# A change to a kernel

A Trainium2 kernel in raw Bass. Each change is traced through the code before it is run; then its result is given, and at the end why.

## The inputs

From the reference program:

~~~python
kernel_name = 'mk_flamingo_gated_d1_seqx_r8_6d6b5d'
~~~

The reference program's inputs, by name, type and shape:

~~~text
x: float32 [4, 256, 256]
ctx_1024: float32 [4, 256, 128]
g_xattn: float32 [1]
g_ffn: float32 [1]
L0_xattn_Wq: float32 [128, 128]
L0_xattn_bq: float32 [128]
L0_xattn_Wk: float32 [128, 128]
L0_xattn_bk: float32 [128]
L0_ffn_rw1: float32 [256, 128]
L0_ffn_rw2: float32 [128, 8]
L0_ffn_w1: float32 [8, 256, 1024]
L0_ffn_b1: float32 [8, 1024]
L0_ffn_w2: float32 [8, 1024, 256]
L0_ffn_b2: float32 [8, 256]
~~~

## The kernel

This version passes the check below. Parts that the changes do not touch are left out, as marked.

~~~python
import concourse.bass as bass
from concourse import mybir
from contextlib import ExitStack
P = 128
B, L, D = 4, 256, 256
C = 128
TOK = B * L
T = TOK // P
N_EXP, HID, TOPK = 8, 1024, 2
DC = D // P
HC = HID // P
RH = 128
EPS = 1e-5
BLOCKS = (TOPK * TOK + N_EXP + N_EXP * (P - 1)) // P
# ... lines 15 to 22 stand in the diff
QW = D * HID // P // 2
RING = 6
PIECE = 256
CAT = 2 * N_EXP + 1
PARTS_A, PARTS_B = (0, 0, 0, 1, 1, 2), (0, 1, 2, 0, 1, 0)
KCAT = len(PARTS_A) * CAT
# ... lines 29 to 37 left out
C_END = C_DUM + N_EXP
C_TILE = C_END + N_EXP
C_PART = C_TILE + T
C_ALL = C_PART + 3
def flamingo_moe_kernel(nc, x, x_turned, ctx_turned, first, rw1, rw2, w1, b1_turned, w2, b2, consts, out):
    F32, F16, BF16, I32 = mybir.dt.float32, mybir.dt.float16, mybir.dt.bfloat16, mybir.dt.int32
    ALU = mybir.AluOpType
    ACT = mybir.ActivationFunctionType
    X = mybir.AxisListType.X
    ctx = ExitStack()
    with ctx:
        def sb(name, shape, dt):
            return ctx.enter_context(nc.sbuf_tensor(name, shape, dt))
# ... lines 51 to 58 stand in the diff
        w1_hi, w1_lo = [w[:, :, :].rearrange("p (e q) n -> p e q n", q=QPE) for w in (w_hi, w_lo)]
        w2_hi, w2_lo = [w[:, :, :].rearrange("p (e j q) (c n) -> p e j (q c) n", j=2, q=2, n=D) for w in (w_hi, w_lo)]
        stage = sb("stage", [P, RING, QW], F32)
# ... lines 62 to 66 left out
        w1_words = [w[:, :, :].bitcast(mybir.dt.int32).rearrange("p (e q) n -> p e (q n)", q=QPE) for w in (w_hi, w_lo)]
        FETCH_SLOT = QUARTERS % RING
# ... lines 69 to 76 stand in the diff
        cf = sb("cf", [P, T, C], F32)
        cfT = sb("cfT", [P, TOK], F32)
        qT = sb("qT", [P, TOK], F32)
        kT = sb("kT", [P, TOK], F32)
        prob = sb("prob", [P, 2, 2, L], F32)
# ... lines 82 to 87 left out
        lnx_flat = lnx[:, :, :].rearrange("p t n -> p (t n)")
# ... lines 89 to 101 left out
        cb = sb("cb", [KCAT, D], F32)
# ... lines 103 to 118 left out
        iota16 = sb("iota16", [P, P], F16)
        col0 = sb("col0", [P, P], F16)
        te = [P, T, N_EXP]
        TE = T * N_EXP
# ... lines 123 to 135 left out
        REST = BLOCKS - N_EXP
        oh_first = oh[:, 0:TOPK * TE].rearrange("p (k t e) -> p k t e", k=TOPK, t=T)
        oh_rest = lnx_flat[:, 6 * D:7 * D].bitcast(F16)[:, 0:TOPK * T * REST].rearrange("p (k n) -> p k n", n=REST)
        Etok = sb("Etok", [P, TOPK, T, N_EXP], F16)
        ltok = sb("ltok", [P, TOPK, T], F32)
        ohr = prob[:, :, :, :].rearrange("p a b n -> p (a b n)").bitcast(F16).rearrange(
            "p (k n) -> p k n", n=P)
        eb = sb("eb", [P, BLOCKS], I32)
        used_i = sb("used_i", [P, 3], I32)
# ... lines 145 to 151 stand in the diff
        held_v = sb("held_v", [P, 1], F32)
# ... lines 153 to 174 stand in the diff
        h_hi = cf[:, :, :].rearrange("p t n -> p (t n)").bitcast(F16).rearrange(
            "p (u c n) -> p u c n", u=2, c=HC)
# ... lines 177 to 184 stand in the diff
        scratch = bank[6]
        lg2, sc, dlg2 = [scratch[:, TE * n:TE * n + TE].rearrange("p (t e) -> p t e", t=T) for n in range(3)]
        at = 3 * TE
        pick = scratch[:, at:at + TOPK * T].rearrange("p (k t) -> p k t", k=TOPK)
        slot, r_i = [scratch[:, at + n * TOPK * T:at + (n + 1) * TOPK * T].bitcast(I32) for n in (1, 2)]
        r_f = scratch[:, at + 3 * TOPK * T:at + 4 * TOPK * T]
# ... lines 191 to 197 stand in the diff
        thr = cst[:, C_THR:C_THR + N_EXP]
        eend = cst[:, C_END:C_END + N_EXP]
# ... lines 200 to 206 stand in the diff
        in_xT = [sem("in_xT0"), sem("in_xT1")]
        in_x = [sem("in_x0"), sem("in_x1")]
        in_router, in_bias = sem("in_router"), sem("in_bias")
        in_w = [sem(f"in_w{r}") for r in range(RING)]
        in_late = [sem(f"in_late{r}") for r in range(RING)]
        hi_ready, lo_pool, lo_dve = sem("hi_ready"), sem("lo_pool"), sem("lo_dve")
# ... lines 213 to 220 left out
        mixed, x2_ready, xn_ready = sem("mixed"), sem("x2_ready"), sem("xn_ready")
# ... lines 222 to 224 left out
        choice_ready, counted, onehot_ready, rest_ready, codes_done, index_ready, eb_ready = [
            sem(n) for n in ("choice_ready", "counted", "onehot_ready", "rest_ready", "codes_done", "index_ready",
                             "eb_ready")]
        yidx_ready = sem("yidx_ready")
        elg_ready, hh_ready, hi_pool = sem("elg_ready"), sem("hh_ready"), sem("hi_pool")
        w1_fetched = [sem("w1_fetched0"), sem("w1_fetched1")]
# ... lines 231 to 249 stand in the diff
            if RING <= q < 2 * RING:
                return in_late[q - RING], 16
            return in_w[q % RING], 16 * (q // RING + (q < RING))
        def homes_free(engine, q):
            if q >= FIRST_LATE_HOME:
                wait_weights(engine, 2 * RING - 1)
# ... lines 256 to 263 left out
        def wait_weights(engine, q):
            for dve in (False, True):
                mine = [k for k in range(q + 1) if by_dve(k) == dve]
                if mine:
                    engine.wait_ge(*low_done(mine[-1]))
        FIRST_DEV, SECOND_DEV = (1, 3), (2, 4, 5, 6)
        JN = BLOCKS // 2
        LEAST = (TOPK * TOK + N_EXP + P - 1) // P
        LEAST_LAST, LEAST_ODD = (LEAST - 1) // 2, LEAST // 2
        def count(engine, col, least, most):
            return engine.value_load(used_i[0:1, col:col + 1], min_val=0, max_val=most - least) + least
        def last_pair(engine):
            return count(engine, 0, LEAST_LAST, JN - 1)
        def odd_blocks(engine):
# ... lines 278 to 284 stand in the diff
        def static(i):
            return isinstance(i, int) and i < NS
        def xg_slot(i, u):
            return i % 4 if static(i) else u
# ... lines 289 to 303 stand in the diff
            return gathered[u], 8 * (i - u) - 16
        block = ctx.enter_context(nc.Block())
        @block.sync
        def _(sp):
# ... lines 308 to 316 left out
            sp.dma_start(cst[:, :], consts).then_inc(in_cst, 16)
            for q in range(QUARTERS):
                if q >= 2 * RING:
                    before = q - RING if q >= 3 * RING else q - 2 * RING
# ... lines 321 to 326 stand in the diff
                    src = w1[e, P * half:P * half + P, :]
# ... lines 328 to 331 left out
                sp.dma_start(dst, src).then_inc(loaded_w(q)[0], 16)
# ... lines 333 to 341 left out
            def fetch_w1(j, u):
                e = sp.value_load(eb[0:1, bass.ds(2 * j + u, 1)], min_val=0, max_val=N_EXP - 1)
                if not isinstance(j, int) or j > JS:
                    sp.wait_ge(h_done, 4 * j + 2 * u - 2)
                for h in range(2):
                    sp.dma_start(w1f[:, u, h, :].bitcast(I32).unsqueeze(1),
                                 w1_words[h][:, bass.ds(e, 1), 0:QW]).then_inc(w1_fetched[u], 16)
            sp.wait_ge(eb_ready, 1)
            wait_weights(sp, QUARTERS - 3)
            fetch_w1(JS, 0)
# ... lines 352 to 369 stand in the diff
                        fetch_w1(j, u)
# ... lines 371 to 389 stand in the diff
            def pieces(q, a, b):
                wait(*high_done(q))
# ... lines 392 to 412 left out
            def hold(n):
                nc.gpsimd.tensor_tensor(out=held[:, n:n + 1], in0=cst[:, 0:1], in1=cst[:, 0:1], op=ALU.add)
            def gather(i, u):
                s = xg_slot(i, u)
                if static(i):
                    rows = gidx[:, i:i + 1]
                else:
# ... lines 420 to 422 left out
                    rows = gcol[:, s:s + 1]
                nc.gpsimd.indirect_dma_start(
                    out=xg[:, s, :], out_offset=None, in_=x_table,
                    in_offset=bass.IndirectOffsetOnAxis(ap=rows, axis=0)).then_inc(gathered[s], 16)
            def refill(i, u, freed, landed):
                wait(tr_x, freed + 1)
                wait(gathered[xg_slot(i, u)], landed)
                gather(i, u)
            def put(i, u):
                slot_free(pool, i, u)
                if static(i):
                    rows = yidx[:, i:i + 1]
                else:
                    nc.gpsimd.tensor_copy(ycol[:, u:u + 1], yidx[:, bass.ds(i, 1)]).then_inc(ycol_ready, 1)
# ... lines 437 to 447 stand in the diff
            nc.gpsimd.tensor_copy(upper16[:, :], cst[:, C_UP:C_UP + P])
# ... lines 449 to 468 left out
            refill(5, 1, 1, 16)
# ... lines 470 to 475 stand in the diff
            put(1, 1)
# ... lines 477 to 479 left out
            wait(index_ready, 2)
# ... lines 481 to 485 left out
            def pair(j):
                for u in range(2):
# ... lines 488 to 523 stand in the diff
                act.dma_start(cfT[:, 512 * h:512 * h + 512], ctx_turned[:, 512 * h:512 * h + 512]).then_inc(in_ctx[h], 16)
            def high(a, b):
                for q in range(a, b):
                    act.wait_ge(*loaded_w(q))
                    homes_free(act, q)
                    nc.scalar.activation(w_hi[:, q, :], staged(q), ACT.Copy).then_inc(hi_ready, 1)
# ... lines 530 to 629 left out
            def hidden_high(i, u, half):
# ... lines 631 to 633 left out
                nc.scalar.activation(h_hi[:, u, 4 * half:4 * half + 4, :],
                                     bank[(0 if u == 0 else 6) + half][:, :].rearrange("p (c n) -> p c n", n=P),
                                     ACT.Copy).then_inc(hh_ready, 1)
            at_half = (18, 18, 19, 20, 21, 22, 23, 24, 25, 27, 28, 29, 30, 31, 32, 32, 32)
            act.wait_ge(in_bias, 16)
            for i in range(NS):
# ... lines 640 to 645 stand in the diff
            def catT_copies():
                act.wait_ge(tr_cat, 1)
                for h in range(2):
                    nc.scalar.activation(catT[:, 4 * P * h:4 * P * (h + 1)], aside[h].bitcast(BF16)[0:KCAT, :],
                                         ACT.Copy).then_inc(catT_ready, 1)
            def gelus(i, u, aside_of_half=None):
                e = act.value_load(eb[0:1, bass.ds(i, 1)], min_val=0, max_val=N_EXP - 1)
                for half in range(2):
                    gelu_half(i, u, e, half)
# ... lines 655 to 687 stand in the diff
            def step(ins):
                steps[0] += 1
                ins.then_inc(v_step, 1)
                dve.wait_ge(v_step, steps[0])
            def low(q):
                dve.wait_ge(*high_done(q))
                homes_free(dve, q)
                nc.vector.tensor_tensor(out=w_lo[:, q, :], in0=staged(q), in1=w_hi[:, q, :],
                                        op=ALU.subtract).then_inc(lo_dve, 1)
# ... lines 697 to 832 left out
            kf = [P, FOUR, P]
# ... lines 834 to 840 left out
            nc.vector.scalar_tensor_tensor(out=gidx[:, 0:N_EXP], in0=code[:, 0:N_EXP], scalar=-1.0, in1=first,
                                           op0=ALU.mult, op1=ALU.max).then_inc(index_ready, 1)
# ... lines 843 to 845 left out
            ee = [P, N_EXP, N_EXP]
# ... lines 847 to 856 stand in the diff
                                        axis=X, op=ALU.add).then_inc(yidx_ready, 1)
# ... lines 858 to 935 left out
            def hidden_low(i, u, half):
                cs = slice(4 * half, 4 * half + 4)
                dve.wait_ge(hh_ready, 2 * i + half + 1)
                nc.vector.tensor_tensor(out=h_lo[:, u, cs, :], in0=hidden_of(u, half), in1=h_hi[:, u, cs, :],
                                        op=ALU.subtract).then_inc(h_ready, 1)
# ... lines 941 to 947 stand in the diff
                step(nc.vector.tensor_reduce(out=z[:, :], in_=elg[:, :, :], axis=X, op=ALU.add))
                step(nc.vector.reciprocal(z[:, :], z[:, :]))
                step(nc.vector.tensor_tensor(out=wp2, in0=e2,
                                             in1=elg[:, :, :].rearrange("p t e -> p (t e)").unsqueeze(1).broadcast_to(kte),
                                             op=ALU.mult))
                step(nc.vector.tensor_reduce(out=wk[:, :, :], in_=wprod, axis=X, op=ALU.add))
# ... lines 954 to 961 stand in the diff
                step(nc.vector.tensor_tensor(out=dcat[:, k, :, :], in0=e_bc(act_f[:, k, :]), in1=E16[:, k, :, :],
                                             op=ALU.subtract))
                step(nc.vector.tensor_tensor(out=dcat[:, k, :, :], in0=dcat[:, k, :, :], in1=t_bc(wk[:, k, :]),
                                             op=ALU.mult))
                step(nc.vector.tensor_tensor(out=wprod[:, k, :, :], in0=e_bc(act_f[:, k, :]), in1=t_bc(wk[:, k, :]),
                                             op=ALU.mult))
            def constant_sum():
# ... lines 969 to 973 left out
            def cat_parts():
                dve.wait_ge(cat_ready, 1)
                part = [cat_split[:, :, CAT * g:CAT * (g + 1)] for g in range(len(PARTS_A))]
# ... lines 977 to 982 left out
                nc.vector.tensor_copy(part[4], part[3]).then_inc(cat_split_ready, 1)
            def constant_parts():
                dve.wait_ge(in_cb, 16 * 2 * len(PARTS_B))
                step(nc.vector.tensor_copy(cb_parts[0], cb[:, :]))
                step(nc.vector.tensor_tensor(out=cb_rest, in0=cb[:, :], in1=cb_parts[0], op=ALU.subtract))
# ... lines 988 to 1026 stand in the diff
                for q in ahead[i]:
                    low(q)
# ... lines 1029 to 1036 left out
                elif i == 4:
                    experts_of_blocks(aside[u])
# ... lines 1039 to 1056 stand in the diff
                    work()
            loaded = {}
# ... lines 1059 to 1119 stand in the diff
            e_bank = [1, 2, 0, 7]
# ... lines 1121 to 1231 left out
            def rest_of_codes():
                pe.wait_ge(rest_ready, 1)
                for kt in range(TOPK * T):
# ... lines 1235 to 1240 stand in the diff
                for c in range(2 * DC):
# ... lines 1242 to 1285 left out
            def w1_count(j):
                return 32 * j - 32 * (JS - 1)
            tokens_tr(0, 0)
            for i in range(NS):
                u = i % 2
                wait_weights(pe, QPE * i + 1)
                for half in range(2):
# ... lines 1293 to 1296 left out
                        tokens_tr(i + 1, 1 - u)
# ... lines 1298 to 1303 stand in the diff
                    if i == NS - 1 and half == 0:
# ... lines 1305 to 1309 left out
                        used = used_blocks(pe)
            def half_block(i, u, e, half, x_count, h_count, w1_next, between=None):
                ups(i, u, None, half, x_count, h_count)
                if half == 0:
                    tokens_tr(i + 1, 1 - u)
# ... lines 1315 to 1375 stand in the diff
                        pe.wait_ge(w1_fetched[1], w1_next[0])
# ... lines 1377 to 1391 stand in the diff
    p = np.arange(P)
# ... lines 1393 to 1409 left out
    for g, part in enumerate(PARTS_B):
# ... lines 1411 to 1446 left out
~~~

## The check

Each version is built for the chip and then run in the instruction-level simulator with its race detector on. The run must end, and the outputs must be finite and agree with the reference within bounds. A version can fail by a data race, a semaphore race, a deadlock, NaN or inf, wrong values, a read of memory that it has not written, or a refusal by the build. The simulator fills memory that was never written with NaN and refuses most reads of bytes that still belong to an earlier tile.

## Change 1, to the kernel above

~~~diff
--- before.py
+++ after.py
@@ -15,8 +15,6 @@
 SLOTS = 1 << (BLOCKS * P - 1).bit_length()
 ROWS_X = 1 + TOK + N_EXP
 ZERO_TOKEN = 1 + TOK
-SECOND = 2 * TOK
-ROWS_Y = SECOND + TOK + 1
 SKIP = 8 * TOK
 QPE = 4
 QUARTERS = QPE * N_EXP
@@ -51,8 +49,8 @@
         def sem(name):
             return ctx.enter_context(nc.semaphore(name))
         x_table = nc.dram_tensor("x_table", [ROWS_X, 2 * D], F16, kind="Internal").ap()
-        y_table = nc.dram_tensor("y_table", [ROWS_Y, D], F32, kind="Internal").ap()
-        w_table = nc.dram_tensor("w_table", [P * TOPK * T, 1], F32, kind="Internal").ap()
+        y0_table = nc.dram_tensor("y0_table", [N_EXP, D], F32, kind="Internal").ap()
+        out_rows = out.rearrange("b l n -> (b l) n")
         w_hi = sb("w_hi", [P, QUARTERS, QW], F16)
         w_lo = sb("w_lo", [P, QUARTERS, QW], BF16)
         filler = w_hi[:, QUARTERS - 1, 0:512]
@@ -69,8 +67,6 @@
         w1f = stage[:, FETCH_SLOT:FETCH_SLOT + 4, :].rearrange("p (u h) n -> p u h n", u=2)
         w1f_hi = [w1f[:, u, 0, :].bitcast(F16).rearrange("p (d n) -> p d n", d=DC) for u in range(2)]
         w1f_lo = [w1f[:, u, 1, :].bitcast(BF16).rearrange("p (d n) -> p d n", d=DC) for u in range(2)]
-        y_in = stage[:, 0:2, :].rearrange("p a (b n) -> p (a b) n", n=D)
-        y_in2 = w_hi[:, 0:QPE, :].rearrange("p a n -> p (a n)").bitcast(F32).rearrange("p (t n) -> p t n", n=D)
         cst = sb("cst", [P, C_ALL], F32)
         xs = sb("xs", [P, T, D], F32)
         lnx = sb("lnx", [P, T, D], F32)
@@ -145,7 +141,6 @@
         code = sb("code", [P, BLOCKS], F32)
         gidx = sb("gidx", [P, BLOCKS], I32)
         yidx = sb("yidx", [P, BLOCKS], I32)
-        yt2 = sb("yt2", [P, BLOCKS], F32)
         gcol = sb("gcol", [P, 4], I32)
         ycol = sb("ycol", [P, 2], I32)
         held = sb("held", [P, N_EXP + 4], F32)
@@ -153,22 +148,19 @@
         warm = sb("warm", [P, 3], F32)
         z = sb("z", [P, T], F32)
         wk = sb("wk", [P, TOPK, T], F32)
-        wk_rows = sb("wk_rows", [P, TOPK, T], F32)
+        wk_parts = sb("wk_parts", [P, 3, TOPK * T], BF16)
+        wk_left = sb("wk_left", [P, TOPK * T], F32)
+        w_of = sb("w_of", [P, BLOCKS], F32)
+        ohw = kT[:, 4 * P:TOK].bitcast(BF16)
+        ohw_first = ohw[:, 0:TOPK * T * 3 * N_EXP].rearrange("p (k n e) -> p k n e", n=3, e=N_EXP)
+        ohw_rest = ohw[:, 0:TOPK * T * 3 * REST].rearrange("p (k n e) -> p k n e", n=3, e=REST)
         act_f = sb("act_f", [P, TOPK, N_EXP], F32)
         cat = sb("cat", [P, T, CAT], F32)
         catT = kT[:, 0:4 * P].bitcast(BF16)[0:KCAT, :]
         cb_rest, cat_rest = qT[0:KCAT, 0:D], qT[:, 0:T * CAT].rearrange("p (t e) -> p t e", t=T)
         cb_parts = [qT[0:KCAT, D + P * n:D + P * n + P].bitcast(BF16) for n in range(3)]
-        cb_wide = qT[0:KCAT, D + 3 * P:D + 5 * P].bitcast(BF16)
-        cb_split = cb_wide[:, 0:D]
+        cb_split = qT[0:KCAT, D + 3 * P:D + 4 * P].bitcast(BF16)
         cat_split = lnx_flat[:, 4 * D:4 * D + T * KCAT // 2].bitcast(BF16).rearrange("p (t e) -> p t e", t=T)
-        zeros = lnx_flat[:, 7 * D:8 * D]
-        owner = prob[:, :, :, :].rearrange("p a b n -> p (a b n)").bitcast(F16).rearrange("p (u t n) -> p u t n", u=2, t=T)
-        last_token = sb("last_token", [P, 2], F32)
-        last_row = sb("last_row", [P, 2], I32)
-        last_f = sb("last_f", [P, 2], F32)
-        last_i = sb("last_i", [P, 4, 2], I32)
-        w_slot = sb("w_slot", [P, 2], F32)
         xg = probT[:, :, :, :].rearrange("p a b n -> p (a b n)").bitcast(F16).rearrange(
             "p (u n) -> p u n", u=4)
         xT = cfT[:, 0:2 * D].bitcast(F16).rearrange("p (u n) -> p u n", u=2)
@@ -177,8 +169,6 @@
         h_lo = lnT[:, :, :, :].rearrange("p a b n -> p (a b n)").bitcast(BF16).rearrange(
             "p (u c n) -> p u c n", u=2, c=HC)
         ysb = lnx_flat[:, 0:4 * D].rearrange("p (u n) -> p u n", u=4)
-        yw_hi = [ysb[:, 2 + u, 0:P].bitcast(F16) for u in range(2)]
-        yw_lo = [ysb[:, 2 + u, P:D].bitcast(BF16) for u in range(2)]
         bank = [ctx.enter_context(nc.psum_tensor(f"bank{i}", [P, 512], F32)) for i in range(8)]
         tokens_p = bank[1][:, L:L + T]
         dlg = bank[3][:, 0:TE].rearrange("p (t e) -> p t e", t=T)
@@ -191,7 +181,6 @@
         second = scratch[:, 4 * TE:5 * TE].rearrange("p (t e) -> p t e", t=T)
         sprod = scratch[:, 6 * TE:8 * TE].rearrange("p (k t e) -> p k t e", k=TOPK, t=T)
         aside = [bank[2 + u][:, 2 * P:4 * P] for u in range(2)]
-        tile_of = [aside[u][:, 0:T] for u in range(2)]
         ident = cst[:, C_ID:C_ID + P]
         desc = cst[:, C_DESC:C_DESC + N_EXP]
         lt = cst[:, C_LT:C_LT + N_EXP * (N_EXP + 1)].rearrange("p (a b) -> p a b", a=N_EXP)
@@ -200,7 +189,6 @@
         iota_b = cst[:, C_BLK:C_BLK + BLOCKS]
         tokp1 = cst[:, C_TOK:C_TOK + TOPK * T].rearrange("p (k t) -> p k t", k=TOPK)
         dcode = cst[:, C_DUM:C_DUM + N_EXP]
-        tile_base = cst[:, C_TILE:C_TILE + T]
         in_part = [cst[0:KCAT, C_PART + n:C_PART + n + 1] for n in range(3)]
         in_cst, in_first = sem("in_cst"), sem("in_first")
         in_ctx = [sem("in_ctx0"), sem("in_ctx1")]
@@ -231,19 +219,15 @@
         gcol_ready, ycol_ready = sem("gcol_ready"), sem("ycol_ready")
         gathered = [sem(f"gathered{s}") for s in range(4)]
         used_ready = sem("used_ready")
-        scattered = [sem(f"scattered{s}") for s in range(4)]
+        added, base_sent = sem("added"), sem("base_sent")
+        y0_sent = [sem(f"y0_sent{e}") for e in range(N_EXP)]
+        ohw_ready, w_codes_done = sem("ohw_ready"), sem("w_codes_done")
+        const_done, const_out = sem("const_done"), sem("const_out")
         tr_x, xT_ready, h_done, gelu_done, h_ready, y_done, y_ready = [
             sem(n) for n in ("tr_x", "xT_ready", "h_done", "gelu_done", "h_ready", "y_done", "y_ready")]
         tr_cat, catT_ready, cat_ready, cat_split_ready, cb_ready, in_cb, out_ready, out_sent = [
             sem(n) for n in ("tr_cat", "catT_ready", "cat_ready", "cat_split_ready", "cb_ready", "in_cb", "out_ready",
                              "out_sent")]
-        wk_ready, place_ready = sem("wk_ready"), sem("place_ready")
-        weights_sent, row_ready, zeros_ready, zeros_sent, in_w_slot, owner_ready = [
-            sem(n) for n in ("weights_sent", "row_ready", "zeros_ready", "zeros_sent", "in_w_slot", "owner_ready")]
-        high_y, low_y = [[sem(f"{n}_y{u}") for u in range(2)] for n in ("high", "low")]
-        first_scaled, first_added, both_added, all_added = [
-            sem(n) for n in ("first_scaled", "first_added", "both_added", "all_added")]
-        in_y = [[sem(f"in_y{k}_{q}") for q in range(T // 2)] for k in range(TOPK)]
         DVE_QUARTERS = (4, 5, 10, 11, 12, 13, 15, 17, 18, 19, 20, 22, 24, 25, 26, 28, 29, 30, 31)
         POOL_HIGHS = (0, 1, 2, 3, 7)
         def loaded_w(q):
@@ -278,7 +262,6 @@
             return count(engine, 1, LEAST_ODD, JN)
         def used_blocks(engine):
             return count(engine, 2, LEAST, BLOCKS)
-        OUT_BANK = (2, 3, 6, 7)
         FOUR = 4
         NS = N_EXP
         JS = NS // 2
@@ -289,15 +272,24 @@
         Y_SLOT = (0, 1, 2, 3, 2, 3, 0, 1)
         def y_slot(i, u):
             return Y_SLOT[i] if static(i) else u
-        def scattered_by(i, u):
-            if static(i):
-                return scattered[Y_SLOT[i]], 16 * (i // 4 + 1)
-            return scattered[u], 8 * (i - u) - 16
+        CONST_BEHIND = 12
+        def adds_with(i):
+            if isinstance(i, int) and i <= CONST_BEHIND + 1:
+                return i + 1 + (i > CONST_BEHIND)
+            return i + 3
         def slot_free(engine, i, u):
             if not static(i):
-                engine.wait_ge(scattered[u], 8 * (i - u) - 32)
+                before = i - 2
             elif i >= 4:
-                engine.wait_ge(scattered[Y_SLOT[i]], 16)
+                before = Y_SLOT.index(Y_SLOT[i])
+            else:
+                return
+            if isinstance(before, int) and before < NS:
+                engine.wait_ge(y0_sent[before], 16)
+            if isinstance(before, int) and before <= CONST_BEHIND:
+                engine.wait_ge(added, 16 * adds_with(before))
+            else:
+                engine.wait_ge(added, 16 * before + 48)
         def tokens_in(i, u):
             if static(i):
                 return gathered[i % 4], 16 * (i // 4 + 1)
@@ -321,6 +313,10 @@
                     sp.wait_ge(*high_done(before))
                     sp.wait_ge(*low_done(before))
                 if q == 18:
+                    sp.wait_ge(x2_ready, T)
+                    for h in range(2):
+                        sp.dma_start(out[2 * h:2 * h + 2, :, :].rearrange("b (p j) n -> p b j n", p=P),
+                                     xs[:, 4 * h:4 * h + 4, :]).then_inc(base_sent, 16)
                     sp.wait_ge(gathered[0], 16)
                 e, half = q // QPE, q % 2
                 if q % QPE < 2:
@@ -352,18 +348,19 @@
             fetch_w1(JS, 1)
             sp.wait_ge(used_ready, 1)
             jl, odd = last_pair(sp), odd_blocks(sp)
-            for u in range(2):
-                fetch_w1(JS + 1, u)
-            sp.wait_ge(wk_ready, 1)
-            sp.dma_start(w_table.rearrange("(p n) o -> p (n o)", p=P),
-                         wk_rows[:, :, :].rearrange("p k n -> p (k n)")).then_inc(weights_sent, 16)
+            def send_y0(e):
+                sp.wait_ge(y_ready, e + 1)
+                sp.dma_start(y0_table[e:e + 1, :], ysb[0:1, Y_SLOT[e], :]).then_inc(y0_sent[e], 16)
+            send_y0(NS - 2)
+            fetch_w1(JS + 1, 0)
+            send_y0(NS - 1)
+            for e in range(NS):
+                sp.wait_ge(y0_sent[e], 16)
+            for g in range(len(PARTS_B)):
+                sp.dma_start(cb[CAT * g:CAT * g + N_EXP, :], y0_table).then_inc(in_cb, 16)
+            fetch_w1(JS + 1, 1)
             for u in range(2):
                 fetch_w1(JS + 2, u)
-            for i in range(JS, NS):
-                sp.wait_ge(*scattered_by(i, i % 2))
-            for g in range(len(PARTS_B)):
-                sp.dma_start(cb[CAT * g:CAT * g + N_EXP, :],
-                             y_table[ZERO_TOKEN:ZERO_TOKEN + N_EXP, :]).then_inc(in_cb, 16)
             with sp.Fori(JS + 3, JN - 1) as j:
                 with sp.If(j < jl):
                     for u in range(2):
@@ -371,19 +368,7 @@
             fetch_w1(jl, 0)
             with sp.If(jl < odd):
                 fetch_w1(jl, 1)
-            wait_weights(sp, QUARTERS - 1)
-            sp.wait_ge(zeros_sent, 32)
-            sp.wait_ge(scattered[0], 16 * jl - 32)
-            sp.wait_ge(scattered[1], 16 * odd - 48)
-            for k, q in [(k, q) for k in range(TOPK) for q in range(T // 2)]:
-                r0 = 1 + k * SECOND + 2 * q * P
-                sp.dma_start((y_in, y_in2)[k][:, 2 * q:2 * q + 2, :],
-                             y_table[r0:r0 + 2 * P, :].rearrange("(p t) n -> p t n", p=P)).then_inc(in_y[k][q], 16)
-            for q in range(T // 2):
-                sp.wait_ge(out_ready, q + 1)
-                sp.dma_start(out.rearrange("b (p j) n -> p b j n", p=P)[:, q, :, :],
-                             y_in[:, 2 * q:2 * q + 2, :]).then_inc(out_sent, 16)
-            sp.wait_ge(out_sent, 16 * (T // 2))
+            sp.wait_ge(base_sent, 32)
         @block.gpsimd
         def _(pool):
             wait = pool.wait_ge
@@ -437,11 +422,18 @@
                     wait(ycol_ready, i - NS + 1)
                     rows = ycol[:, u:u + 1]
                 wait(y_ready, i + 1)
+                if not isinstance(i, int) or i > 0:
+                    wait(added, 16 * adds_with(i) - 16)
                 hold(i if static(i) else NS + u)
                 nc.gpsimd.indirect_dma_start(
-                    out=y_table, out_offset=bass.IndirectOffsetOnAxis(ap=rows, axis=0),
-                    in_=ysb[:, y_slot(i, u), :], in_offset=None, bounds_check=ROWS_Y - 1,
-                    oob_is_err=False).then_inc(scattered[y_slot(i, u)], 16)
+                    out=out_rows, out_offset=bass.IndirectOffsetOnAxis(ap=rows, axis=0),
+                    in_=ysb[:, y_slot(i, u), :], in_offset=None, bounds_check=TOK - 1,
+                    oob_is_err=False, compute_op=ALU.add).then_inc(added, 16)
+            def add_constants(h):
+                wait(const_out, 4 * h + 4)
+                wait(added, 16 * (CONST_BEHIND + 1 + 2 * h))
+                nc.gpsimd.dma_start(out[2 * h:2 * h + 2, :, :].rearrange("b (p j) n -> p b j n", p=P),
+                                    xs[:, 4 * h:4 * h + 4, :], accum_op=ALU.add).then_inc(added, 16)
             wait(in_cst, 16)
             nc.gpsimd.tensor_copy(ident16[:, :], ident)
             nc.gpsimd.tensor_copy(identb[:, :], ident)
@@ -470,6 +462,7 @@
             refill(6, 0, 2, 16)
             lows(16, 17)
             wait(yidx_ready, 1)
+            wait(base_sent, 32)
             put(0, 0)
             refill(7, 1, 3, 16)
             lows(21, 22)
@@ -488,36 +481,23 @@
                     refill(2 * j + 2 + u, u, 2 * j + u, 16 * (j - 1))
                     put(2 * j - 2 + u, u)
             pool.wait_ge(used_ready, 1)
-            jl, odd, used = last_pair(pool), odd_blocks(pool), used_blocks(pool)
-            pair(JS)
-            nc.gpsimd.memset(zeros, 0.0).then_inc(zeros_ready, 1)
-            for u, b in ((0, 2 * jl), (1, 2 * odd - 1)):
-                nc.gpsimd.tensor_copy(last_row[:, u:u + 1], yidx[:, bass.ds(b, 1)]).then_inc(row_ready, 1)
-            pair(JS + 1)
-            pair(JS + 2)
-            wait(zeros_ready, 1)
-            wait(row_ready, 2)
-            for u in range(2):
-                nc.gpsimd.indirect_dma_start(
-                    out=y_table, out_offset=bass.IndirectOffsetOnAxis(ap=last_row[:, u:u + 1], axis=0),
-                    in_=zeros, in_offset=None, bounds_check=ROWS_Y - 1, oob_is_err=False).then_inc(zeros_sent, 16)
-            pair(JS + 3)
-            wait(weights_sent, 16)
-            wait(place_ready, 1)
-            for u in range(2):
-                nc.gpsimd.indirect_dma_start(
-                    out=w_slot[:, u:u + 1], out_offset=None, in_=w_table,
-                    in_offset=bass.IndirectOffsetOnAxis(ap=last_i[:, 0, u:u + 1], axis=0)).then_inc(in_w_slot, 16)
+            jl, used = last_pair(pool), used_blocks(pool)
+            for j in range(JS, JS + 4):
+                for u in range(2):
+                    refill(2 * j + 2 + u, u, 2 * j + u, 16 * (j - 1))
+                    put(2 * j - 2 + u, u)
+                    if j == JS + 3:
+                        add_constants(u)
             with pool.Fori(JS + 4, JN - 1) as j:
                 with pool.If(j < jl):
                     pair(j)
             put(2 * jl - 2, 0)
+            put(2 * jl - 1, 1)
+            put(2 * jl, 0)
             with pool.If(2 * jl + 1 < used):
-                put(2 * jl - 1, 1)
-            for q in range(T // 2):
-                wait(first_scaled, q + 1)
-                nc.gpsimd.tensor_tensor(out=y_in[:, 2 * q:2 * q + 2, :], in0=y_in[:, 2 * q:2 * q + 2, :],
-                                        in1=xs[:, 2 * q:2 * q + 2, :], op=ALU.add).then_inc(first_added, 1)
+                put(2 * jl + 1, 1)
+            wait(added, 16 * used + 32)
+            hold(0)
         @block.scalar
         def _(act):
             for h in range(2):
@@ -640,6 +620,9 @@
                 for half in range(2):
                     gelu_half(i, i % 2, i, half)
                     hidden_high(i, i % 2, half)
+                    if half == 0 and i >= 2:
+                        act.wait_ge(y_ready, i - 1)
+                        act.dma_start(y0_table[i - 2:i - 1, :], ysb[0:1, Y_SLOT[i - 2], :]).then_inc(y0_sent[i - 2], 16)
                     high(at_half[2 * i + half], at_half[2 * i + half + 1])
             act.wait_ge(used_ready, 1)
             jl, used = last_pair(act), used_blocks(act)
@@ -655,33 +638,15 @@
                     hidden_high(i, u, half)
                     if half == 0 and aside_of_half:
                         aside_of_half()
-            with act.Fori(JS, JN - 1) as j:
+            for i in range(NS, NS + 4):
+                gelus(i, i % 2, catT_copies if i == NS + 2 else None)
+            with act.Fori(JS + 2, JN - 1) as j:
                 with act.If(j < jl):
                     for u in range(2):
                         gelus(2 * j + u, u)
-            gelus(2 * jl, 0, catT_copies)
-            def high_of_y(i, u):
-                act.wait_ge(y_done, i + 1)
-                act.wait_ge(in_w_slot, 32)
-                act.wait_ge(scattered[2 + u], 32)
-                nc.scalar.activation(yw_hi[u], bank[4 + u][:, 0:D], ACT.Copy, scale=w_slot[:, u:u + 1]).then_inc(high_y[u], 1)
-            def scale_first(q):
-                act.wait_ge(in_y[0][q], 16)
-                for t in (2 * q, 2 * q + 1):
-                    last = nc.scalar.activation(y_in[:, t, :], y_in[:, t, :], ACT.Copy, scale=wk[:, 0, t:t + 1])
-                last.then_inc(first_scaled, 1)
-            with act.If(used < 2 * jl + 2):
-                high_of_y(2 * jl - 1, 1)
-                for q in range(T // 2):
-                    scale_first(q)
-                high_of_y(2 * jl, 0)
-            with act.Else():
+            gelus(2 * jl, 0)
+            with act.If(2 * jl + 1 < used):
                 gelus(2 * jl + 1, 1)
-                high_of_y(2 * jl, 0)
-                scale_first(0)
-                high_of_y(2 * jl + 1, 1)
-                for q in range(1, T // 2):
-                    scale_first(q)
         @block.vector
         def _(dve):
             steps = [0]
@@ -847,10 +812,9 @@
             ec = [P, N_EXP, N_EXP + 1]
             kb = [P, TOPK * T, REST]
             def scatter_rows(a, b, c, spare):
-                nc.vector.tensor_scalar(spare, c, 0.0, float(SKIP), ALU.is_equal, ALU.mult)
-                step(nc.vector.tensor_scalar(yt2[:, a:b], c, 0.0, float(SECOND), ALU.is_lt, ALU.mult))
-                step(nc.vector.tensor_tensor(out=spare, in0=spare, in1=yt2[:, a:b], op=ALU.add))
-                step(nc.vector.tensor_tensor(out=yidx[:, a:b], in0=spare, in1=gidx[:, a:b], op=ALU.add))
+                step(nc.vector.tensor_scalar(spare, c, 0.0, float(SKIP), ALU.is_equal, ALU.mult))
+                step(nc.vector.scalar_tensor_tensor(out=yidx[:, a:b], in0=spare, scalar=-1.0, in1=gidx[:, a:b],
+                                                    op0=ALU.add, op1=ALU.add))
             def counts_of_choices():
                 nc.vector.tensor_reduce(out=tot[:, :, :],
                                         in_=bank[5][:, 0:P].rearrange("p (k t e) -> p k e t", k=TOPK, t=T),
@@ -941,7 +905,8 @@
             def y_copy(i, u):
                 dve.wait_ge(y_done, i + 1)
                 slot_free(dve, i, u)
-                nc.vector.tensor_copy(ysb[:, y_slot(i, u), :], bank[4 + u][:, 0:D]).then_inc(y_ready, 1)
+                w = w_of[:, i:i + 1] if isinstance(i, int) else w_of[:, bass.ds(i, 1)]
+                nc.vector.tensor_scalar(ysb[:, y_slot(i, u), :], bank[4 + u][:, 0:D], w, None, ALU.mult).then_inc(y_ready, 1)
             wp2 = wprod.rearrange("p k t e -> p k (t e)")
             def weights_of_choices():
                 dve.wait_ge(elg_ready, 1)
@@ -954,8 +919,27 @@
                 step(nc.vector.scalar_tensor_tensor(out=wk[:, :, :], in0=wk[:, :, :], scalar=tg[:, 1:2],
                                                     in1=z[:, :].unsqueeze(1).broadcast_to([P, TOPK, T]),
                                                     op0=ALU.mult, op1=ALU.mult))
-                nc.vector.tensor_copy(wk_rows[:, :, :].rearrange("p k (j b) -> p k j b", j=2),
-                                      wk[:, :, :].rearrange("p k (b j) -> p k j b", j=2)).then_inc(wk_ready, 1)
+            def parts_of_weights():
+                whole = wk[:, :, :].rearrange("p k t -> p (k t)")
+                step(nc.vector.tensor_copy(wk_parts[:, 0, :], whole))
+                step(nc.vector.tensor_tensor(out=wk_left[:, :], in0=whole, in1=wk_parts[:, 0, :], op=ALU.subtract))
+                step(nc.vector.tensor_copy(wk_parts[:, 1, :], wk_left[:, :]))
+                step(nc.vector.tensor_tensor(out=wk_parts[:, 2, :], in0=wk_left[:, :], in1=wk_parts[:, 1, :],
+                                             op=ALU.subtract))
+            def weights_at(to, codes, width):
+                for n in range(3):
+                    nc.vector.scalar_tensor_tensor(
+                        out=to[:, :, n, :], in0=codes, scalar=0.0,
+                        in1=wk_parts[:, n, :].unsqueeze(2).broadcast_to([P, TOPK * T, width]),
+                        op0=ALU.not_equal, op1=ALU.mult).then_inc(ohw_ready, 1)
+            def weights_of_rows(a, b, sums, done):
+                n = b - a
+                dve.wait_ge(w_codes_done, done)
+                step(nc.vector.tensor_copy(w_of[:, a:b], sums[:, 0:n]))
+                step(nc.vector.tensor_tensor(out=w_of[:, a:b], in0=sums[:, n:2 * n], in1=w_of[:, a:b], op=ALU.add))
+                step(nc.vector.tensor_tensor(out=w_of[:, a:b], in0=sums[:, 2 * n:3 * n], in1=w_of[:, a:b], op=ALU.add))
+                if a == 0:
+                    step(nc.vector.memset(w_of[0:1, a:b], 1.0))
             def constant_weights(k):
                 if k == 0:
                     step(nc.vector.tensor_scalar(act_f[:, :, :], tot[:, :, :], 0.0, None, ALU.is_gt))
@@ -988,39 +972,29 @@
                 step(nc.vector.tensor_copy(cb_parts[1], cb_rest))
                 step(nc.vector.tensor_tensor(out=cb_parts[2], in0=cb_rest, in1=cb_parts[1], op=ALU.subtract))
             def constant_choice():
-                nc.vector.memset(cb_wide[:, D:2 * D], 0.0).then_inc(cb_ready, 1)
                 step(nc.vector.tensor_scalar(cb_split, cb_parts[0], in_part[0], None, ALU.mult))
                 step(nc.vector.scalar_tensor_tensor(out=cb_split, in0=cb_parts[1], scalar=in_part[1], in1=cb_split,
                                                     op0=ALU.mult, op1=ALU.add))
                 nc.vector.scalar_tensor_tensor(out=cb_split, in0=cb_parts[2], scalar=in_part[2], in1=cb_split,
                                                op0=ALU.mult, op1=ALU.add).then_inc(cb_ready, 1)
-            def places_of_weights():
-                for u, b in ((0, 2 * loaded["last_pair"]), (1, 2 * loaded["odd_blocks"] - 1)):
-                    step(nc.vector.tensor_copy(last_f[:, u:u + 1], yidx[:, bass.ds(b, 1)]))
-                row, part, batch, odd_token = [last_i[:, n, :] for n in range(4)]
-                step(nc.vector.tensor_scalar(row, last_f[:, :], 1.0, None, ALU.subtract))
-                nc.vector.tensor_scalar(part, row, L - 2, 3, ALU.bitwise_and, ALU.logical_shift_left)
-                nc.vector.tensor_scalar(batch, row, 8, T + B - 1, ALU.logical_shift_right, ALU.bitwise_and)
-                step(nc.vector.tensor_scalar(odd_token, row, 1, 2, ALU.bitwise_and, ALU.logical_shift_left))
-                step(nc.vector.tensor_tensor(out=part, in0=part, in1=batch, op=ALU.bitwise_or))
-                nc.vector.tensor_tensor(out=row, in0=part, in1=odd_token, op=ALU.bitwise_or).then_inc(place_ready, 1)
-            def owners(u, b):
-                step(nc.vector.tensor_copy(last_token[:, u:u + 1], gidx[:, bass.ds(b, 1)]))
-                step(nc.vector.tensor_scalar(tile_of[u], tile_base, last_token[:, u:u + 1], 0.5, ALU.add, ALU.mult))
-                for t in range(0, T, FOUR):
-                    nc.vector.tensor_tensor(out=owner[:, u, t:t + FOUR, :], in0=iota16[:, :].unsqueeze(1).broadcast_to(kf),
-                                            in1=tile_of[u][:, t:t + FOUR].unsqueeze(2).broadcast_to(kf),
-                                            op=ALU.is_equal).then_inc(owner_ready, 1)
+            def constants_out(t):
+                if t == 0:
+                    dve.wait_ge(base_sent, 32)
+                dve.wait_ge(const_done, t // 2 + 1)
+                for n in range(2):
+                    nc.vector.tensor_copy(xs[:, t + n, :], aside[n]).then_inc(const_out, 1)
             scatter_rows(0, N_EXP, first, scratch[:, 0:N_EXP])
             counts_of_choices()
             low(10)
             low(11)
             xT_copy(0, 0)
-            low(12)
+            weights_of_choices()
+            parts_of_weights()
+            weights_at(ohw_first, oh_first.rearrange("p k t e -> p (k t) e"), N_EXP)
             xT_copy(1, 1)
-            low(13)
+            dve.wait_ge(ohw_ready, 3)
             hidden_low(0, 0, 0)
-            ahead = {0: (15,), 1: (18,), 2: (20,), 3: (22,), 4: (25,), 5: (26,), 6: (30,)}
+            ahead = {0: (12, 13, 15), 1: (18,), 2: (20,), 3: (22,), 4: (25,), 5: (26,), 6: (30,)}
             behind = {0: (17,), 1: (19,), 3: (24,), 5: (28, 29), 6: (31,)}
             for i in range(NS - 1):
                 u = i % 2
@@ -1039,18 +1013,23 @@
                     used_counts(aside[u])
                 for q in behind.get(i, ()):
                     low(q)
+                if i == 0:
+                    weights_of_rows(0, N_EXP, bank[5][:, D:D + 3 * N_EXP], 1)
                 hidden_low(i + 1, 1 - u, 0)
                 y_copy(i, u)
-            def pair(j, between=(), behind=()):
+            weights_at(ohw_rest, oh_rest, REST)
+            def pair(j, early=(), middle=(), behind=()):
                 i = 2 * j
                 hidden_low(i - 1, 1, 1)
                 xT_copy(i + 1, 1)
+                for work in early:
+                    work()
                 hidden_low(i, 0, 0)
                 y_copy(i - 1, 1)
-                for work in between:
-                    work()
                 hidden_low(i, 0, 1)
                 xT_copy(i + 2, 0)
+                for work in middle:
+                    work()
                 hidden_low(i + 1, 1, 0)
                 y_copy(i, 0)
                 for work in behind:
@@ -1059,61 +1038,29 @@
             def load_last_pair():
                 dve.wait_ge(used_ready, 1)
                 loaded["last_pair"] = last_pair(dve)
-            def load_odd_blocks():
-                loaded["odd_blocks"] = odd_blocks(dve)
             def load_used_blocks():
                 loaded["used_blocks"] = used_blocks(dve)
-            pair(JS, (weights_of_choices, load_last_pair), (load_odd_blocks,))
-            jl, odd = loaded["last_pair"], loaded["odd_blocks"]
-            pair(JS + 1, (lambda: constant_weights(0), lambda: constant_weights(1)), (constant_sum, places_of_weights))
-            pair(JS + 2, (cat_parts,), (lambda: owners(0, 2 * jl), load_used_blocks))
-            used = loaded["used_blocks"]
-            pair(JS + 3, (lambda: owners(1, 2 * odd - 1),), (constant_parts, constant_choice))
+            pair(JS, (lambda: weights_of_rows(N_EXP, BLOCKS, bank[4][:, D + REST:D + 4 * REST], 2),), (),
+                 (lambda: constant_weights(0), lambda: constant_weights(1), constant_sum, cat_parts))
+            pair(JS + 1, (), (load_last_pair, load_used_blocks), (constant_parts, constant_choice))
+            jl, used = loaded["last_pair"], loaded["used_blocks"]
+            pair(JS + 2, (lambda: constants_out(0),), (lambda: constants_out(2),))
+            pair(JS + 3, (lambda: constants_out(4),), (lambda: constants_out(6),))
             with dve.Fori(JS + 4, JN - 1) as j:
                 with dve.If(j < jl):
                     pair(j)
-            def low_of_y(u):
-                dve.wait_ge(high_y[u], 1)
-                nc.vector.scalar_tensor_tensor(out=yw_lo[u], in0=bank[4 + u][:, 0:D], scalar=w_slot[:, u:u + 1], in1=yw_hi[u],
-                                               op0=ALU.mult, op1=ALU.subtract).then_inc(low_y[u], 1)
-            def add_second(q):
-                dve.wait_ge(first_added, q + 1)
-                dve.wait_ge(in_y[1][q], 16)
-                for t in (2 * q, 2 * q + 1):
-                    last = nc.vector.scalar_tensor_tensor(out=y_in[:, t, :], in0=y_in2[:, t, :], scalar=wk[:, 1, t:t + 1],
-                                                          in1=y_in[:, t, :], op0=ALU.mult, op1=ALU.add)
-                last.then_inc(both_added, 1)
             hidden_low(2 * jl - 1, 1, 1)
             xT_copy(2 * jl + 1, 1)
             hidden_low(2 * jl, 0, 0)
-            def add_last(q):
-                dve.wait_ge(both_added, q + 1)
-                dve.wait_ge(all_added, q + 1)
-                nc.vector.tensor_tensor(out=y_in[:, 2 * q:2 * q + 2, :], in0=bank[OUT_BANK[q]][:, :].rearrange(
-                    "p (t n) -> p t n", t=2), in1=y_in[:, 2 * q:2 * q + 2, :], op=ALU.add).then_inc(out_ready, 1)
-            def add_rest():
-                add_second(2)
-                add_last(0)
-                add_second(3)
-                for q in range(1, T // 2):
-                    add_last(q)
+            y_copy(2 * jl - 1, 1)
+            hidden_low(2 * jl, 0, 1)
             with dve.If(used < 2 * jl + 2):
-                hidden_low(2 * jl, 0, 1)
-                low_of_y(1)
-                add_second(0)
-                low_of_y(0)
-                add_second(1)
-                add_rest()
+                y_copy(2 * jl, 0)
             with dve.Else():
-                y_copy(2 * jl - 1, 1)
-                hidden_low(2 * jl, 0, 1)
                 hidden_low(2 * jl + 1, 1, 0)
-                low_of_y(0)
+                y_copy(2 * jl, 0)
                 hidden_low(2 * jl + 1, 1, 1)
-                low_of_y(1)
-                add_second(0)
-                add_second(1)
-                add_rest()
+                y_copy(2 * jl + 1, 1)
         @block.tensor
         def _(pe):
             mm, tr = nc.tensor.matmul, nc.tensor.transpose
@@ -1235,6 +1182,12 @@
                     last = mm(bank[4][:, D:D + REST], ohr[:, kt, :], oh_rest[:, kt, :], start=(kt == 0),
                               stop=(kt == TOPK * T - 1))
                 last.then_inc(codes_done, 1)
+            def weights_of_codes(to, at, ready):
+                pe.wait_ge(ohw_ready, ready)
+                for kt in range(TOPK * T):
+                    last = mm(to, ohr[:, kt, :], at[:, kt, :, :].rearrange("p n e -> p (n e)"), start=(kt == 0),
+                              stop=(kt == TOPK * T - 1))
+                last.then_inc(w_codes_done, 1)
             def tokens_tr(i, u):
                 s = xg_slot(i, u)
                 pe.wait_ge(*tokens_in(i, u))
@@ -1298,6 +1251,8 @@
                     if i:
                         wait_weights(pe, QPE * i - 2 + half)
                         downs(1 - u, i - 1, half, w1_count(JS) if i == NS - 1 else None)
+                    if i == 1 and half == 0:
+                        weights_of_codes(bank[5][:, D:D + 3 * N_EXP], ohw_first, 3)
                     if i == 4 and half == 0:
                         pe.wait_ge(y_ready, 3)
                         rest_of_codes()
@@ -1315,61 +1270,53 @@
                 downs(1 - u, e, half, w1_next)
                 if between:
                     between()
+            def value(count):
+                return count if isinstance(count, int) else pe.snap(count)
             def counts_at(j):
-                x_count = [pe.snap(2 * j + 1), pe.snap(2 * j + 2)]
-                h_count = [pe.snap(4 * j - 1 + n) for n in range(4)]
-                w1_next = [pe.snap(w1_count(j)), pe.snap(w1_count(j + 1))]
+                x_count = [value(2 * j + 1), value(2 * j + 2)]
+                h_count = [value(4 * j - 1 + n) for n in range(4)]
+                w1_next = [value(w1_count(j)), value(w1_count(j + 1))]
                 ea, eb_ = [pe.snap(r, min_val=0, max_val=N_EXP - 1) for r in experts]
                 return x_count, h_count, w1_next, ea, eb_
-            def pair(j):
+            def pair(j, asides=(None, None)):
                 x_count, h_count, w1_next, ea, eb_ = counts_at(j)
-                half_block(2 * j, 0, ea, 0, x_count[0], h_count[0], None)
+                half_block(2 * j, 0, ea, 0, x_count[0], h_count[0], None, asides[0])
                 half_block(2 * j, 0, ea, 1, x_count[0], h_count[1], w1_next[0])
                 load_experts(j + 1)
-                half_block(2 * j + 1, 1, eb_, 0, x_count[1], h_count[2], None)
+                half_block(2 * j + 1, 1, eb_, 0, x_count[1], h_count[2], None, asides[1])
                 half_block(2 * j + 1, 1, eb_, 1, x_count[1], h_count[3], w1_next[1])
-            wait_weights(pe, QUARTERS - 1)
-            with pe.Fori(JS, JN - 1) as j:
-                with pe.If(j < jl):
-                    pair(j)
             def cat_tr():
                 pe.wait_ge(cat_split_ready, 4)
-                pe.wait_ge(xT_ready, x_count[1])
+                pe.wait_ge(xT_ready, NS + 4)
                 for t in range(T):
                     last = tr(aside[t // 4].bitcast(BF16)[0:KCAT, P * (t % 4):P * (t % 4) + P], cat_split[:, t, :],
                               identb[:, :])
                 last.then_inc(tr_cat, 1)
+            def constants_of(t):
+                if t == 0:
+                    pe.wait_ge(cb_ready, 1)
+                    pe.wait_ge(catT_ready, 2)
+                else:
+                    pe.wait_ge(const_out, t)
+                pe.wait_ge(xT_ready, NS + 6 + t // 2)
+                for n in range(2):
+                    last = mm(aside[n], catT[:, P * (t + n):P * (t + n) + P], cb_split, start=True, stop=True)
+                last.then_inc(const_done, 1)
+            wait_weights(pe, QUARTERS - 1)
+            pair(JS, (lambda: weights_of_codes(bank[4][:, D + REST:D + 4 * REST], ohw_rest, 6), None))
+            pair(JS + 1, (cat_tr, None))
+            pair(JS + 2, (lambda: constants_of(0), lambda: constants_of(2)))
+            pair(JS + 3, (lambda: constants_of(4), lambda: constants_of(6)))
+            with pe.Fori(JS + 4, JN - 1) as j:
+                with pe.If(j < jl):
+                    pair(j)
             x_count, h_count, w1_next, ea, eb_ = counts_at(jl)
-            half_block(2 * jl, 0, ea, 0, x_count[0], h_count[0], None, cat_tr)
+            half_block(2 * jl, 0, ea, 0, x_count[0], h_count[0], None)
             half_block(2 * jl, 0, ea, 1, x_count[0], h_count[1], None)
-            def constants_of(q):
-                t = 2 * q
-                mm(bank[OUT_BANK[q]][:, :], catT[:, P * t:P * t + P], cb_wide, start=True, stop=False)
-                mm(bank[OUT_BANK[q]][:, D:2 * D], catT[:, P * t + P:P * t + 2 * P], cb_split, start=False, stop=False)
-            def owned_by(u, final):
-                pe.wait_ge(high_y[u], 1)
-                pe.wait_ge(low_y[u], 1)
-                for t in range(T):
-                    o = bank[OUT_BANK[t // 2]][:, (t % 2) * D:(t % 2 + 1) * D]
-                    mm(o, owner[:, u, t, :], yw_hi[u], start=False, stop=False)
-                    last = mm(o, owner[:, u, t, :], yw_lo[u], start=False, stop=(final and t % 2 == 1))
-                    if final and t % 2:
-                        last.then_inc(all_added, 1)
-            def first_constants():
-                pe.wait_ge(cb_ready, 2)
-                pe.wait_ge(catT_ready, 2)
-                constants_of(0)
-                constants_of(1)
             with pe.If(used < 2 * jl + 2):
-                first_constants()
                 for half in range(2):
                     pe.wait_ge(h_ready, h_count[2 + half])
                     downs(0, eb_, half)
-                constants_of(2)
-                constants_of(3)
-                pe.wait_ge(owner_ready, 2 * T // FOUR)
-                owned_by(1, False)
-                owned_by(0, True)
             with pe.Else():
                 for half in range(2):
                     if half == 0:
@@ -1377,15 +1324,9 @@
                     ups(2 * jl + 1, 1, None, half, x_count[1], h_count[2 + half])
                     downs(0, eb_, half)
                 el = pe.value_load(eb[0:1, bass.ds(2 * jl + 1, 1)], min_val=0, max_val=N_EXP - 1)
-                first_constants()
                 for half in range(2):
                     pe.wait_ge(h_ready, 4 * jl + 3 + half)
                     downs(1, el, half)
-                constants_of(2)
-                constants_of(3)
-                pe.wait_ge(owner_ready, 2 * T // FOUR)
-                owned_by(0, False)
-                owned_by(1, True)
 def shape_constants():
     import numpy as np
     c = np.zeros((P, C_ALL), np.float32)
~~~

### Trace

1. Diff, in order.
 - Constants: `SECOND` and `ROWS_Y` go.
 - DRAM: `y_table` and `w_table` go. `y0_table` [8,256] comes, and `out_rows` is a view of `out`.
 - SBUF: `y_in`, `y_in2`, `yt2`, `owner`, `zeros`, `last_*` and `w_slot` go. `wk_parts`, `wk_left`, `w_of` and `ohw` (in `kT[:, 512:1024]`) come.
 - Semaphores: `scattered` becomes one chained `added`. `base_sent`, `y0_sent[8]`, `ohw_ready`, `w_codes_done`, `const_done` and `const_out` come.
 - SP: the base copy of `xs` goes to `out`, `send_y0` is added, `cb` loads move earlier, and the tail goes.
 - Pool: scatters accumulate into `out`, and `add_constants` is added.
 - ACT: sends y0 rows; `catT_copies` moves to block 10.
 - DVE: weights are computed early, `y_copy` scales, `constants_out` is added.
 - PE: `weights_of_codes` goes to banks 5 and 4; `cat_tr` and `constants_of` run beside blocks 10 and 12 to 15.

2. Sizes. BLOCKS = (2048+8+1016)//128 = 24, REST = 16, JN = 12, LEAST = 2183//128 = 17. So `jl` is 8..11 and the unrolled blocks 8..15 always exist. `ohw` holds 1024 bf16; `ohw_first` takes 16*3*8 = 384 and `ohw_rest` 768. Both fit. `catT` takes `kT[:, 0:512]`, disjoint. `cb_split` ends at D+4P = 768 of `qT`. SBUF use changes only by small tiles.

3. Row indices. `yidx = spare - 1 + gidx`. A token code of ±(n+1) gives n, in 0..1023. A code of 0 gives 8191, above `bounds_check=TOK - 1`. A dummy code of 1025+e gives 1024+e, also skipped. One block is one expert, and a token's two experts differ, so no valid index repeats within a DMA. The Trainium skill says repeated indices in one accumulating scatter lose additions; none repeats here.

4. Does every accumulate wait for the one before? Puts 0..12 are adds 1..13. `add_constants(0)` waits 16*13 and is add 14. `put(13)` waits 16*15-16 = 224, which is 14 adds. `add_constants(1)` waits 16*15 and is add 16. `put(14)` waits 16*17-16 = 256. The register form i+3 holds from 14 up. The final wait, 16*used+32, is exactly the used puts plus two. `put(0)` waits `base_sent` 32. The skill's rule on accumulating DMAs (wait for the earlier one's semaphore) is kept, and with one DMA in flight `added` has no ambiguous value.

5. Slots of `ysb`. Y_SLOT gives before = 2,3,0,1 for i = 4..7, then i-2 for 8 up. `y_copy(8)` waits `y0_sent[6]` and added 16*7 = 112. `y_copy(14)` has the integer 12 and waits 16*13. `y_copy(15)` is reached with a register and waits 16*13+48 = 256, stricter than `adds_with(13)` = 15. Can that wait hang? It needs `add_constants(1)`, which needs `const_out` 8, finished in pair(7), before `y_copy(15)`. Pool's `refill(17,...)` needs tr_x 16, from the transpose beside block 14. No cycle.

6. y0 rows. ACT sends e = 0..5 at i = 2..7 after `y_ready` e+1; SP sends 6 and 7. `y_copy(4)` waits `y0_sent[2]`, sent by ACT at i=4 after `y_ready` 3, that is `y_copy(2)`. `y_copy(5)` waits `y0_sent[3]`, sent at i=5. Both precede in time without a loop. On SP, `fetch_w1(5,0)` waits h_done 18, block 8 finished, whose weights were already fetched. `send_y0(7)` needs `y_copy(7)`, from block 8's half blocks. `fetch_w1(5,1)` waits 20 and feeds block 11, while the y0 waits before it need only block 7. Closed.

7. Weights. `weights_of_choices` now waits `elg_ready` before block 0. ACT's printed lines after the expert loop raise no `elg_ready`, so its source is earlier. The backing of `wprod` and `e2` is left out, so that alias cannot be checked. The three bf16 parts keep about 24 bits. `memset(w_of[0:1, 0:8], 1.0)` leaves the constant row unscaled, and each change of `w_of` goes through `step`. The product `ohr` (fp16) by bf16 is a mix already used with `yw_lo`. `ohr` lives in `prob`, whose later user `owner` is gone. `oh_rest` at 6D:7D misses `cat_split`, which ends at 4D+408.

8. Are `w_codes_done` banks safe? For bank 5 at i=1: `ohw_ready` 3 comes after `counts_of_choices` on DVE, and y(1) starts only at i=2 after `hidden_low(1, ...)`, which follows `weights_of_rows`. For bank 4 at block 8: `ohw_ready` 6 follows `y_copy(6)`, the open group is y(7) in bank 5, and y(8) starts after `hidden_low(8,0,0)`, behind the read. `start=True` therefore clears no open group. `ohw_rest` overwrites `ohw_first` after `w_codes_done` 1 was waited for.

9. Moved lows. `low(12)` and `low(13)` now follow `hidden_low(0,0,0)`. Quarters 12..17 reuse staging after quarters 0..5, so ACT's highs up to 18 do not depend on them. Quarter 18 needs low 12 and ACT wants it only after block 0's first half. The order 10,11,12,13,15 of `lo_dve` is kept. The SP wait on `x2_ready` T precedes an existing wait on `gathered[0]`, itself downstream of the same rows.

10. Constants in banks 2 and 3. `constants_of(0)` waits xT_ready 14, `xT_copy(13)`, issued by DVE before `constants_out(0)`. The others wait 15, 16, 17, matching the copies of 14, 15, 16. Could tokens_tr(14) write bank 2 while DVE reads `aside[0]`? The `ups` of block 13 gets h_count 4*6+1 = 25, raised by `hidden_low(12,0,0)`, which DVE issues after `constants_out(0)`. The explicit `h_ready` waits before bare `downs` calls suggest `ups` holds that wait; its body is left out. The middle calls are placed alike, before `hidden_low(13,1,0)`, count 27.

11. `catT_copies` on ACT, block 10. It reads columns 256:512 of banks 2 and 3 after `hidden_high(10, 0, 0)`. Tokens of block 12 are transposed beside block 11, after h_ready 21, which does not order them behind these copies. The destination is left out; if it is columns 0:256 of bank 2, the bytes are disjoint but the bank is shared. The skill makes a simultaneous touch a collision. Time: two 512-column copies are about 1.2 µs. PE has a half block still to run and then the `ups` of block 11 after `hidden_low(10,0,0)`. Overlap is unlikely, though no printed semaphore forbids it. This stays the open risk.

12. `xs` is overwritten by `constants_out` only after `base_sent` 32, and `add_constants(h)` reads it after const_out 4h+4. The layouts match: tile t is batch t//2, token 2p + t%2. The DMA pairs [P,2,2,256] with [P,4,256], equal in elements and order. The build's view of that shape is not shown.

13. Tail. With used = 2jl+1, DVE makes `y_copy(2jl)` and Pool puts 2jl; otherwise both add 2jl+1. ACT and PE branch on the same count.

14. Forecast. Counts, slots and indices close. The riskiest new access is the chained accumulate into `out`, closed by `wait(added, 16 * adds_with(i) - 16)`. Remaining doubts are the bank sharing of step 11, the unseen alias of `wprod`, and the shape pairing. None is certain, so a pass is the more likely result.

Verdict before the run: it passes the check (chance of passing: 69 in 100).

### Result

The version failed with a data race.

~~~text
PsumBankConflict: PSUM bank conflict (core 0): PE WRITE(bank2) and the earlier Activation READ(bank2) both use PSUM bank 2, partitions 0-31, and nothing orders them: the earlier instruction is Activation instruction #185 and engine PE is only synchronized with Activation instructions through #184.
Prior Instruction I-1510 : ACT Activation wait:S[tr_cat]>=1 out=[dt.bfloat16@kT_set:[[2048, 102], [1, 512]]] in=[dt.bfloat16@bank2_set+512:[[1024, 102], [1, 512]], 0, 1, 0] func=ActivationFunctionType.Copy  update:S[catT_ready]++1
Current Instruction I-4155 :  PE Matmult wait:S[gathered0]>=80 out=[dt.float16@bank2_set:[[1024, 128], [1, 128]]] in=[dt.float16@ident16_set:[[128, 128], [1, 128]], dt.float16@probT_set:[[2048, 128], [1, 128]]] start_tensor_calc=True stop_tensor_calc=True is_transpose=True tile_size=(128, 128) tile_position=(0, 0) 
~~~

## Trying a fix

Step 11 found it: Activation instruction #185, the bank2 copy in `catT_copies` after `S[tr_cat]>=1`, meets block 12's transpose (`gathered0` at 80). A repair must make PE wait for `catT_ready` 2 before block 11; bank 3's copy is then covered as well.

~~~diff
--- before.py
+++ after.py
@@ -1284,4 +1284,6 @@
                 half_block(2 * j, 0, ea, 1, x_count[0], h_count[1], w1_next[0])
                 load_experts(j + 1)
+                if isinstance(j, int) and j == JS + 1:
+                    pe.wait_ge(catT_ready, 2)
                 half_block(2 * j + 1, 1, eb_, 0, x_count[1], h_count[2], None, asides[1])
                 half_block(2 * j + 1, 1, eb_, 1, x_count[1], h_count[3], w1_next[1])
~~~

With both ACT copies finished before block 11, the transposes of blocks 12 and 13 cannot meet them. No cycle arises: the copies need `cat_tr` and the first half of block 10, both issued before the new wait. The constants' reads stay ordered by `h_ready` 25, 27, 29 and 31. The remaining risk is a later fault that this stop hid, in the accumulating DMAs or the tail. Chance of passing: 77 in 100.

The patched version passed the check.

The run confirms that PE is now ordered behind the reported read, and the check found no second fault; the patched version was not run on a chip. The patch cures the race and gives up overlap of block 11's first `ups` with the cat copies. "must ... before block 11" is too strong: `catT_ready` 1 just before `tokens_tr(12, 0)` would do. Bank 3 was already ordered, and the wait in `constants_of(0)` is now redundant.

## Why change 1 failed

The deciding rule, in both the message and the Trainium skill's PSUM page, goes by bank and quadrant: a read in columns 256:512 and a write in columns 0:256 of one bank need an order between their engines. A chip could be harmed: if the accesses overlap, the skill gives PSUM_COLLISION and wrong reads. Overlap was not run.

Before the change, `catT_copies` went with block 2*jl. `cat_tr` followed that block's token transpose, and `first_constants` waited for `catT_ready` before the constants were written to banks 2 and 3.

The trace in hindsight. Step 11 reached the right pair of accesses, then set it aside: "Overlap is unlikely, though no printed semaphore forbids it." It assumed that about 1.2 µs of copying would end in time. A race detector asks for a semaphore path, and the step had shown that none is printed. Step 14 then ranked this with vague doubts.

The step did not treat bank 3 on its own. Bank 3's next token transpose stands beside block 12, behind the `ups` that is given h_ready 23; the ACT write behind that count follows both cat copies in ACT's queue, so bank 3 was ordered. This rests on `ups` holding the wait; its body is left out, but PE's being synchronized through Activation #184 fits the same wait at h_ready 21 one block earlier.

Step 9 is slightly off: `at_half` begins 18, 18, 19, so ACT reaches quarter 18 after block 0's second half, not its first. That does not weaken its conclusion. The doubts of steps 7, 12 and 14 about `wprod` and the DMA shape pairing did not show up: the patched version keeps both and passes.

To carry over. When a PSUM access on one engine is moved, list the accesses of the other engines to the same bank and quadrant on both sides of its new place, and require a semaphore path between each of them and the moved access; disjoint columns and a time estimate do not replace it.
